# A change to a kernel

A Trainium2 kernel in raw Bass for eight cores. Each change is traced through the code before it is run; then its result is given, and at the end why.

## The inputs

The reference program's inputs, by name, type and shape, before any split over the cores:

~~~text
L0_attn_x: float32 [8, 256, 256]
L0_attn_wq: float32 [256, 2048]
L0_attn_wk: float32 [256, 2048]
L0_attn_wv: float32 [256, 2048]
L0_attn_conv_q: float32 [4, 2048]
L0_attn_conv_k: float32 [4, 2048]
L0_attn_conv_v: float32 [4, 2048]
L0_attn_wfa: float32 [256, 128]
L0_attn_wfb: float32 [128, 16]
L0_attn_wb: float32 [256, 16]
L0_attn_wga: float32 [256, 128]
L0_attn_wgb: float32 [128, 2048]
L0_attn_a_log: float32 [16]
L0_attn_dt_bias: float32 [16]
L0_attn_o_norm_w: float32 [128]
L0_attn_wo: float32 [2048, 256]
L0_attn_ln1_w: float32 [256]
L0_attn_ln2_w: float32 [256]
L0_attn_w_gate: float32 [256, 1024]
L0_attn_w_up: float32 [256, 1024]
L0_attn_w_down: float32 [1024, 256]
L0_ffn_router_w: float32 [256, 8]
L0_ffn_Wa: float32 [8, 256, 128]
L0_ffn_Wb: float32 [8, 128, 256]
~~~

## The kernel

This version passes the check below. Parts that the changes do not touch are left out, as marked.

~~~python
from contextlib import ExitStack
import concourse.bass as bass
from concourse import mybir
F32 = mybir.dt.float32
F32R = mybir.dt.float32r
U32 = mybir.dt.uint32
ALU = mybir.AluOpType
ACT = mybir.ActivationFunctionType
AX = mybir.AxisListType
LOG_EXP = "natural_log_exp_and_others"
SILU = "silu_and_others"
CORES = 8
P = 128
T, D = 256, 256
KT = D // P
TT_ = T // P
H, DH = 16, 128
TAPS = 4
NE, RANK = 8, 128
PAIRS = NE // 2
LOW, INNER = 128, 1024
NM = INNER // P
GM = 3
PER = 2
UNITS = H // PER
CH = PER * TT_
N = CH * P
WSLOTS = 4
OSLOTS = 2
SUB = 32
SUBS = P // SUB
BATCH = 2
BATCHES = UNITS // BATCH
POOL_SUMS = 6
INVERT_STEPS = 10
SHARE = (0, 0, 9, 11)
ROUND_STEPS = ((2, 7, 0, 0), (0, 3, 2, 2), (0, 1, 3, 0))
FAR_BATCH = 2
BLOCKS = BATCH * CH * SUBS
SETS = P // BLOCKS
WIDE = SUB // SETS
YSLOTS = 4
EPS = 1e-6
LN_EPS = 1e-5
FAR = -30720.0
def wait(eng, sem, value):
    if value > 0:
        eng.wait_ge(sem, value)
def spread(ap, shape, axis=2):
    return ap.unsqueeze(axis).to_broadcast(shape)
class Semaphores:
    def __init__(self, nc, ctx):
        self.nc, self.all = nc, {}
        ctx.callback(self.release)
    def __call__(self, name):
        if name not in self.all:
            self.all[name] = self.nc.alloc_semaphore(name=name)
        return self.all[name]
    def release(self):
        self.nc.clear_and_free_semaphores(list(self.all.values()))
        self.nc.all_engine_barrier()
class Tiles:
    pass
class Steps:
    def __init__(self, sem):
        self.sem, self.count = sem, 0
    def next(self):
        self.count += 1
        return self.sem, 1
    def wait(self, eng):
        eng.wait_ge(self.sem, self.count)
def three_products(nc, out, left, right, halves, first=True, last=True, right_low=None, **more):
    passes = [(a, b, k) for a, b in ((0, 0), (1, 0), (0, 1)) for k in range(halves)]
    for i, (a, b, k) in enumerate(passes):
        if right_low and (b, k) == (1, 0):
            nc.tensor.wait_ge(*right_low)
        done = nc.tensor.matmul(out, left(a, k), right(b, k), start=(first and i == 0),
                                stop=(last and i == len(passes) - 1), **more)
    return done
def by_chunk(x):
    return x.rearrange("p (c i) -> p c i", c=CH)
def half(ap, second):
    return ap.rearrange("p (b c) i -> p b c i", c=TT_)[:, :, second, :]
def by_tile(bank):
    return bank[:].rearrange("p (t d) -> p t d", t=TT_)
def allocate(nc, ctx):
    def sb(name, shape, dt=F32):
        place[name] = -(-nc.sbuf_base // 32) * 32
        return ctx.enter_context(nc.sbuf_tensor(name, shape, dt))
    def rounded(name, room, at, shape):
        return nc.alloc_sbuf_tensor_at(name, shape, F32R, offset=place[room] + 4 * at)[:]
    place = {}
# ... lines 93 to 112 left out
    g.both = sb("both", [P, TT_])
# ... lines 114 to 123 left out
    g.hit1 = sb("hit1", [P, TT_, NE])
    g.hits = sb("hits", [P, TT_, NE])
    g.chosen = sb("chosen", [P, TT_, NE])
    g.comb = sb("comb", [P, TT_, NE])
    g.z = sb("z", [P, TT_, H])
    g.zb = sb("zb", [P, TT_, H])
    g.az = sb("az", [P, TT_, H])
    g.ez = sb("ez", [P, TT_, H])
    g.lz = sb("lz", [P, TT_, H])
    g.ezb = sb("ezb", [P, TT_, H])
    g.softplus = sb("softplus", [P, TT_, H])
    g.decay = sb("decay", [P, H, TT_])
    g.ezb1 = sb("ezb1", [P, TT_, H])
    g.ssq = sb("u_ssq", [P, UNITS * CH])
    g.k2 = sb("u_k2", [P, UNITS * CH])
    g.q2sum = sb("u_q2sum", [P, UNITS * CH])
    g.rk = sb("u_rk", [P, UNITS * CH])
    g.cs = sb("u_cs", [P, UNITS * CH])
    g.cq = sb("u_cq", [P, UNITS * CH])
    g.lnk = sb("u_lnk", [P, UNITS * CH])
    g.nk = sb("u_nk", [P, UNITS * CH])
    g.so = sb("u_so", [P, UNITS * CH])
    g.eo = sb("u_eo", [P, UNITS * CH])
    g.lno = sb("u_lno", [P, UNITS * CH])
    g.fo = sb("u_fo", [P, UNITS * CH])
    g.ident = sb("ident", [P, P])
    g.ident_r = sb("ident_r", [P, P], F32R)
    g.upto = sb("upto", [P, P])
    g.after = sb("after", [P, P])
    g.far_r = sb("far_r", [P, P], F32R)
    g.iota = sb("iota", [P, NE])
    g.fence = sb("fence", [P, 4])
    g.ln1 = sb("ln1", [P, KT])
    g.ln2 = sb("ln2", [P, KT])
    g.onorm = sb("onorm", [P, 1])
    room = sb("experts_or_gates", [P, UNITS * N])
    g.wa = room[:, 0:KT * NE * RANK].rearrange("p (k e r) -> p k e r", k=KT, e=NE)
    g.wb = room[:, KT * NE * RANK:].rearrange("p (e d) -> p e d", e=NE)
    g.gT = room[:].rearrange("p (u n) -> p u n", u=UNITS)
    g.router = sb("router", [P, KT, NE])
    room = sb("projections_or_mlp", [P, WSLOTS * 3 * KT * PER * DH])
    g.wqkv = room[:].rearrange("p (s c k n) -> p s c k n", s=WSLOTS, c=3, k=KT)
    g.w_gate = room[:, 0:KT * INNER].rearrange("p (k n) -> p k n", k=KT)
    g.w_up = room[:, KT * INNER:2 * KT * INNER].rearrange("p (k n) -> p k n", k=KT)
    g.w_down = room[:, 2 * KT * INNER:].rearrange("p (m n) -> p m n", m=NM)
    g.wgb = sb("wgb", [LOW, WSLOTS, PER * DH])
    g.wo = sb("wo", [P, OSLOTS, PER, D])
# ... lines 171 to 216 left out
    g.O = by_chunk(g.conv[2][:])
    g.OG = g.xnT[:].rearrange("p k t -> p (k t)")
    g.og_parts = [rounded("og_hi", "experts_or_gates", 0, [P, UNITS, N]), rounded("og_lo", "Pt", 0, [P, UNITS, N])]
    g.wo_hi = rounded("wo_hi", "qT", 0, [P, UNITS, PER, D])
    g.wo_lo = rounded("wo_lo", "wo", 0, [P, OSLOTS, PER, D])
    g.second = g.hc[0]
    g.act_g = g.conv[0:2]
    g.act_m = g.hc
    g.act_hi = [rounded(f"act_hi{i}", "vT", i * N, [P, N]) for i in range(2)]
    g.act_lo = [rounded(f"act_lo{i}", "vT", (2 + i) * N, [P, N]) for i in range(2)]
    g.h_parts = [rounded(f"h2_{part}", room, 0, [P, KT, T]) for part, room in (("hi", "hT"), ("lo", "xnT"))]
    size, low = KT * INNER, "projections_or_mlp"
    g.gate_parts = [rounded("gate_hi", "Lb", 0, [P, KT, INNER]), rounded("gate_lo", low, 0, [P, KT, INNER])]
    g.up_parts = [rounded("up_hi", "Lt", 0, [P, KT, INNER]), rounded("up_lo", low, size, [P, KT, INNER])]
    g.down_parts = [rounded("down_hi", "Lt", size, [P, NM, D]), rounded("down_lo", low, 2 * size, [P, NM, D])]
    size, low = KT * NE * RANK, "experts_or_gates"
    g.wa_parts = [rounded("wa_hi", "kT", 0, [P, KT, NE, RANK]), rounded("wa_lo", low, 0, [P, KT, NE, RANK])]
    g.wb_parts = [rounded("wb_hi", "kT", size, [P, NE, D]), rounded("wb_lo", low, size, [P, NE, D])]
    g.xn_parts = [rounded(f"xnT_{part}", "qT", i * N, [P, KT, T]) for i, part in enumerate(("hi", "lo"))]
    g.hidden = [[rounded(f"hidden{p}_hi", "qT", (2 + p) * N, [P, N]),
                 rounded(f"hidden{p}_lo", "vT", (UNITS // 2 + p) * N, [P, N])] for p in range(PAIRS)]
    g.bank = [ctx.enter_context(nc.psum_tensor(f"bank{i}", [P, N], F32)) for i in range(8)]
    return g
def ffn_load(sp, g, S, d):
    for e in range(0, NE, 2):
        for k in range(KT):
            sp.dma_start(g.wa[:, k, e:e + 2], d["Wa"][e:e + 2, k * P:(k + 1) * P, :].rearrange("e p r -> p e r")
                         ).then_inc(S(f"experts_in{e}"), 16)
        sp.dma_start(g.wb[:, e:e + 2], d["Wb"][e:e + 2].rearrange("e r d -> r e d")).then_inc(S(f"experts_in{e}"), 16)
def stats_vector(nc, dve, g, S, n, x, who, stats, mv):
    for t in range(TT_):
        last = nc.vector.bn_stats(stats[:, t, :], x[:, t, :])
    last.then_inc(*g.v.next())
    g.v.wait(dve)
    nc.vector.memset(g.fence[:, 0:1], 0.0)
    for t in range(TT_):
        last = nc.vector.bn_aggr(mv[:, t, :], stats[:, t, :])
    last.then_inc(S(who + "_mv"), 1)
VECTOR_SPLITS = [(0, 0), (0, 1), (1, 0), (1, 1), (3, 0)]
POOL_SPLITS = [(2, 0), (2, 1), (3, 1)]
SCALAR_HIGHS = [(0, 0), (0, 1)] + POOL_SPLITS
def expert_parts(g, p, second):
    if second:
        return g.wb[:, 2 * p:2 * p + 2], [x[:, 2 * p:2 * p + 2] for x in g.wb_parts]
    return g.wa[:, :, 2 * p:2 * p + 2], [x[:, :, 2 * p:2 * p + 2] for x in g.wa_parts]
def experts_ready(pe, S, n, p, second):
    if n == 0 and (p, second) in VECTOR_SPLITS:
        pe.wait_ge(S("vector_split"), VECTOR_SPLITS.index((p, second)) + 1)
    elif n == 0:
        pe.wait_ge(S("experts_split"), POOL_SPLITS.index((p, second)) + 1)
    else:
        pe.wait_ge(S("experts_split"), len(POOL_SPLITS) + 2 * p + second + 1)
DOWN_BANKS = (2, 4)
def down_bank(g, n, e):
    return g.bank[4 + e % DOWN_BANKS[n]]
def ffn_vector(nc, dve, g, S, n, x, out):
    def split(p, second):
        w, parts = expert_parts(g, p, second)
        if (p, second) in SCALAR_HIGHS:
            dve.wait_ge(S("experts_hi"), SCALAR_HIGHS.index((p, second)) + 1)
        else:
            dve.wait_ge(S(f"experts_in{2 * p}"), 16 * (KT + 1))
            nc.vector.tensor_copy(parts[0], w).then_inc(*g.v.next())
            g.v.wait(dve)
        nc.vector.tensor_tensor(parts[1], w, parts[0].bitcast(F32), ALU.subtract).then_inc(S("vector_split"), 1)
    stats_vector(nc, dve, g, S, n, x, "f", g.f_stats, g.f_mv)
    dve.wait_ge(S("rstd"), n + 1)
    for t in range(TT_):
        last = nc.vector.tensor_scalar(g.xn[:, t, :], x[:, t, :], g.f_mv[:, t, 0:1], g.rstd[:, t:t + 1], ALU.subtract,
                                       ALU.mult)
# ... lines 287 to 296 left out
    nc.vector.tensor_tensor(g.xn_parts[1], g.bank[0][:].rearrange("p (k t) -> p k t", k=KT),
                            g.xn_parts[0].bitcast(F32), ALU.subtract).then_inc(S("xn_lo"), 1)
    nc.vector.tensor_copy(g.xnT[:], g.bank[0][:].rearrange("p (k t) -> p k t", k=KT)).then_inc(S("xnT"), 1)
    if n == 0:
# ... lines 301 to 308 left out
        last = nc.vector.max(g.top[:, t, :], g.logits[:, t, :])
# ... lines 310 to 314 left out
        last = nc.vector.max_index(g.topi[:, t, :], g.top[:, t, :], g.logits[:, t, :])
# ... lines 316 to 344 left out
    for e in range(NE):
        dve.wait_ge(S("down"), n * NE + e + 1)
        for t in range(TT_):
            if e > 0:
                dve.wait_ge(S("weighed"), (n * NE + e - 1) * TT_ + t + 1)
            nc.vector.scalar_tensor_tensor(
                out=out[:, t, :], in0=down_bank(g, n, e)[:, t * D:(t + 1) * D], scalar=g.comb[:, t, e:e + 1],
                in1=(x if e == 0 else out)[:, t, :], op0=ALU.mult, op1=ALU.add).then_inc(S("weighed"), 1)
        if n == 0 and e == NE // 2:
            taps_vector(nc, dve, g, S)
def taps_vector(nc, dve, g, S):
    dve.wait_ge(S("conv_T"), 1)
    for c in range(3):
        last = nc.vector.tensor_copy(g.taps[:, c * TAPS:(c + 1) * TAPS, :],
                                     g.bank[7][:, c * TAPS * H:(c + 1) * TAPS * H].rearrange("p (t h) -> p t h", t=TAPS))
    last.then_inc(S("taps_T"), 1)
def ffn_scalar(nc, act, g, S, n):
    def high_part(p, second):
        w, parts = expert_parts(g, p, second)
        act.wait_ge(S(f"experts_in{2 * p}"), 16 * (KT + 1))
        nc.scalar.activation(parts[0], w, ACT.Copy).then_inc(S("experts_hi"), 1)
    act.wait_ge(S("f_mv"), n + 1)
    nc.scalar.activation(g.lnv[:], g.f_mv[:, :, 1], ACT.Ln, bias=LN_EPS).then_inc(*g.a.next())
# ... lines 368 to 372 left out
    act.wait_ge(S("xT"), n + 1)
    nc.scalar.activation(g.xn_parts[0].rearrange("p k t -> p (k t)"), g.bank[0][:], ACT.Copy).then_inc(S("xn_hi"), 1)
    if n == 0:
        high_part(2, 0)
# ... lines 377 to 381 left out
    def hidden(p):
        act.wait_ge(S("up"), n * PAIRS + p + 1)
        wait(act, S("hc_lo"), n * PAIRS + p - 1)
        nc.scalar.activation(g.hc[p % 2][:], g.bank[2 + p % 2][:], ACT.Copy)
        nc.scalar.activation(g.hidden[p][0], g.bank[2 + p % 2][:], ACT.Copy).then_inc(S("hc"), 1)
    hidden(0)
    act.wait_ge(S("diff2"), n + 1)
# ... lines 389 to 393 left out
def ffn_tensor(nc, pe, g, S, n):
# ... lines 395 to 401 left out
    def up(p):
        if p == 0:
            pe.wait_ge(S("xn_hi"), n + 1)
        experts_ready(pe, S, n, p, 0)
        wait(pe, S("hc"), n * PAIRS + p - 1)
        for i in range(2):
            last = three_products(nc, g.bank[2 + p % 2][:, i * T:(i + 1) * T],
                                  lambda part, k: g.wa_parts[part][:, k, 2 * p + i, :],
                                  lambda part, k: g.xn_parts[part][:, k, :], KT,
                                  right_low=(S("xn_lo"), n + 1) if p == i == 0 else None)
        last.then_inc(S("up"), 1)
    def down(p):
        experts_ready(pe, S, n, p, 1)
        pe.wait_ge(S("hc"), n * PAIRS + p + 1)
        pe.wait_ge(S("hc_lo"), n * PAIRS + p + 1)
        for i in range(2):
            e = 2 * p + i
            wait(pe, S("weighed"), (n * NE + max(e - DOWN_BANKS[n] + 1, 0)) * TT_)
            for t in range(TT_):
                last = three_products(nc, down_bank(g, n, e)[:, t * D:(t + 1) * D],
                                      lambda part, k: g.hidden[p][part][:, i * T + t * P:i * T + (t + 1) * P],
                                      lambda part, k: g.wb_parts[part][:, e, :], 1)
            last.then_inc(S("down"), 1)
# ... lines 425 to 433 left out
    for p in range(PAIRS):
# ... lines 435 to 437 left out
        if n == 0 and p == 1:
            taps_tensor(nc, pe, g, S)
def hidden_low(nc, pool, g, S, n, p):
    pool.wait_ge(S("hc"), n * PAIRS + p + 1)
    nc.gpsimd.tensor_tensor(g.hidden[p][1], g.hc[p % 2][:], g.hidden[p][0].bitcast(F32), ALU.subtract
                            ).then_inc(S("hc_lo"), 1)
def ffn_pool(nc, pool, g, S, n):
    def split(p, second):
        w, parts = expert_parts(g, p, second)
        if n == 0:
            pool.wait_ge(S("experts_hi"), SCALAR_HIGHS.index((p, second)) + 1)
        else:
            pool.wait_ge(S(f"experts_in{2 * p}"), (n + 1) * 16 * (KT + 1))
            nc.gpsimd.tensor_copy(parts[0], w).then_inc(*g.p.next())
            g.p.wait(pool)
        nc.gpsimd.tensor_tensor(parts[1], w, parts[0].bitcast(F32), ALU.subtract).then_inc(S("experts_split"), 1)
    if n == 0:
        split(2, 0)
# ... lines 456 to 474 left out
        last = nc.vector.tensor_scalar(g.res[:, t, :], g.x1[:, t, :], g.a_mv[:, t, 0:1], g.rstd2[:, t:t + 1],
                                       ALU.subtract, ALU.mult)
# ... lines 477 to 481 left out
        last = nc.vector.tensor_scalar(g.xn[:, t, :], g.x1[:, t, :], g.a_mv[:, t, 0:1], g.both[:, t:t + 1],
                                       ALU.subtract, ALU.mult)
# ... lines 484 to 500 left out
def beta_vector(nc, dve, g, S):
    dve.wait_ge(S("ezb"), 1)
    nc.vector.tensor_scalar(g.ezb1[:], g.ezb[:], 1.0, None, ALU.add).then_inc(*g.v.next())
    g.v.wait(dve)
    nc.vector.reciprocal(g.beta[:].rearrange("p h t -> p t h"), g.ezb1[:]).then_inc(S("beta"), 1)
    dve.wait_ge(S("eg"), 1)
    nc.vector.tensor_scalar(g.neg_eg[:], g.eg[:], -1.0, None, ALU.mult)
def gates_scalar(nc, act, g, S):
# ... lines 509 to 520 left out
        last = nc.scalar.activation(g.hT[:, k, :], g.bank[0][:, k * T:(k + 1) * T], ACT.Copy, scale=g.ln1[:, k:k + 1])
    last.then_inc(S("hT"), 1)
    act.wait_ge(S("low"), 1)
    nc.scalar.activation(g.fa[:], g.bank[6][:, 0:T], ACT.Copy).then_inc(S("fa"), 1)
def gate_functions(nc, act, g, S):
    act.wait_ge(S("z"), 1)
    nc.scalar.activation(g.az[:], g.z[:], ACT.Abs).then_inc(*g.a.next())
    g.a.wait(act)
    nc.scalar.activation(g.ez[:], g.az[:], ACT.Exp, scale=-1.0).then_inc(*g.a.next())
    g.a.wait(act)
    nc.scalar.activation(g.lz[:], g.ez[:], ACT.Ln, bias=1.0).then_inc(S("lz"), 1)
    act.wait_ge(S("zb"), 1)
    nc.scalar.activation(g.ezb[:], g.zb[:], ACT.Exp).then_inc(S("ezb"), 1)
def warm(nc, g, products, bank=7):
    for _ in range(products):
        nc.tensor.matmul(g.bank[bank][:, 0:P], g.ident[:], g.ident[:], start=True, stop=True)
def taps_tensor(nc, pe, g, S):
    pe.wait_ge(S("conv_in"), 48)
    for c in range(3):
        last = nc.tensor.transpose(g.bank[7][:, c * TAPS * H:(c + 1) * TAPS * H], g.conv_rows[:, c, :],
                                   g.ident[0:TAPS * H, 0:TAPS * H])
    last.then_inc(S("conv_T"), 1)
# ... lines 543 to 554 left out
    for w, bank in ((g.wfa, 6), (g.wga, 5)):
# ... lines 556 to 558 left out
def gate_products(nc, pe, g, S):
    for t in range(TT_):
        for k in range(KT):
            nc.tensor.matmul(g.bank[4][:, (TT_ + t) * H:(TT_ + t + 1) * H], g.hT[:, k, t * P:(t + 1) * P],
                             g.wbeta[:, k, :], start=(k == 0), stop=(k == KT - 1))
    pe.wait_ge(S("fa"), 1)
    for t in range(TT_):
        last = nc.tensor.matmul(g.bank[4][:, t * H:(t + 1) * H], g.fa[:, t * P:(t + 1) * P], g.wfb[:], start=True,
                                stop=True)
    last.then_inc(S("gates"), 1)
def decay_sums(nc, pe, g, S):
    pe.wait_ge(S("g"), 1)
    nc.tensor.matmul(g.bank[4][:, P:P + H * TT_], g.upto[:], g.decay[:].rearrange("p h t -> p (h t)"), start=True,
                     stop=True).then_inc(S("sums"), 1)
def decay_matrix(nc, pe, g, S, u):
    if u == 0:
        pe.wait_ge(S("gateT"), 1)
        pe.wait_ge(S("taps_T"), 1)
    pe.wait_ge(S("gm"), u + 1)
    wait(pe, S("Pt"), u - 1)
    bank = g.bank[6 + u % 2]
    nc.tensor.matmul(bank[:], g.after[:], g.gm[u % GM], start=True, stop=False)
    nc.tensor.matmul(bank[:], g.ident_r[:], spread(g.far_r[:, :], [P, CH, P], 1), start=False, stop=True
                     ).then_inc(S("D"), 1)
def sub(q):
    return slice(q * SUB, (q + 1) * SUB)
UP, LOW_HALF = slice(0, 2 * SUB), slice(2 * SUB, P)
def turn_inverses(nc, pe, g, S, u):
    pe.wait_ge(S(f"y_in{u % YSLOTS}"), (u // YSLOTS + 1) * 16 * SUBS)
    wait(pe, S("Y"), u)
    for c in range(CH):
        last = nc.tensor.transpose(g.bank[1][:, c * P:(c + 1) * P], g.Y[u % YSLOTS][:, c, :], g.ident[:])
    last.then_inc(S("YT"), 1)
def merge_pairs(nc, pe, g, S, a):
    pe.wait_ge(S("TT"), a + 1)
    for c in range(CH):
        for q in (0, 2):
            last = nc.tensor.matmul(g.bank[1][sub(q + 1), c * SUB:(c + 1) * SUB], g.Lt[sub(q), a, c, sub(q + 1)],
                                    g.TT[sub(q), c, sub(q)], start=True, stop=True,
                                    tile_position=(q * SUB, (q + 1) * SUB))
    last.then_inc(S("F"), 1)
def turn_values(nc, pe, g, S, a):
    wait(pe, S("Vn"), a)
    for j in range(CH):
        last = nc.tensor.transpose(g.bank[0][:, j * P:(j + 1) * P], g.vT[:, a, j * P:(j + 1) * P], g.ident[:])
    last.then_inc(S("VT"), 1)
def finish_pairs(nc, pe, g, S, a):
    Y, bM = g.Y[a % YSLOTS], g.bank[1]
    pe.wait_ge(S("F1"), a + 1)
    for c in range(CH):
        for q in (0, 2):
            nc.tensor.matmul(bM[sub(q), c * SUB:(c + 1) * SUB], g.F1[sub(q + 1), c, :], Y[sub(q + 1), c, sub(q + 1)],
                             start=True, stop=True, tile_position=((q + 1) * SUB, q * SUB))
        last = nc.tensor.matmul(bM[sub(1), (CH + c) * SUB:(CH + c + 1) * SUB], Y[sub(1), c, sub(1)],
                                g.F1[sub(1), c, :], start=True, stop=True, tile_position=(SUB, SUB))
    last.then_inc(S("X"), 1)
def merge_halves(nc, pe, g, S, a):
    pe.wait_ge(S("merged"), a + 1)
    for c in range(CH):
        last = nc.tensor.matmul(g.bank[1][LOW_HALF, c * 2 * SUB:(c + 1) * 2 * SUB], g.Lt[UP, a, c, LOW_HALF],
                                g.TT[UP, c, UP], start=True, stop=True, tile_position=(0, 2 * SUB))
    last.then_inc(S("F'"), 1)
def finish_halves(nc, pe, g, S, a):
    pe.wait_ge(S("F2"), a + 1)
    for c in range(CH):
        last = nc.tensor.matmul(g.bank[1][UP, c * 2 * SUB:(c + 1) * 2 * SUB], g.F2[LOW_HALF, c, :],
                                g.Y[a % YSLOTS][LOW_HALF, c, LOW_HALF], start=True, stop=True,
                                tile_position=(2 * SUB, 0))
    last.then_inc(S("X'"), 1)
def copy_inverses(nc, act, g, S, u):
    act.wait_ge(S("YT"), u + 1)
    wait(act, S("F'"), u)
    nc.scalar.activation(g.TT[:], by_chunk(g.bank[1][:]), ACT.Copy).then_inc(S("TT"), 1)
def copy_pairs(nc, act, g, S, a):
    act.wait_ge(S("F"), a + 1)
    for q in (1, 3):
        last = nc.scalar.activation(g.F1[sub(q)], g.bank[1][sub(q), 0:CH * SUB].rearrange("p (c i) -> p c i", c=CH),
                                    ACT.Copy)
    last.then_inc(S("F1"), 1)
def copy_merged(nc, act, g, S, a):
    act.wait_ge(S("X"), a + 1)
    for q in (0, 2):
        nc.scalar.activation(g.Y[a % YSLOTS][sub(q), :, sub(q + 1)],
                             g.bank[1][sub(q), 0:CH * SUB].rearrange("p (c i) -> p c i", c=CH), ACT.Copy, scale=-1.0)
    nc.scalar.activation(g.TT[sub(1), :, sub(0)],
                         g.bank[1][sub(1), CH * SUB:2 * CH * SUB].rearrange("p (c i) -> p c i", c=CH),
                         ACT.Copy, scale=-1.0).then_inc(S("merged"), 1)
def copy_lower_half(nc, act, g, S, a):
    act.wait_ge(S("F'"), a + 1)
    nc.scalar.activation(g.F2[LOW_HALF], g.bank[1][LOW_HALF, 0:CH * 2 * SUB].rearrange("p (c i) -> p c i", c=CH),
                         ACT.Copy).then_inc(S("F2"), 1)
def copy_halves(nc, act, g, S, a):
    act.wait_ge(S("X'"), a + 1)
    nc.scalar.activation(g.Y[a % YSLOTS][UP, :, LOW_HALF],
                         g.bank[1][UP, 0:CH * 2 * SUB].rearrange("p (c i) -> p c i", c=CH), ACT.Copy, scale=-1.0
                         ).then_inc(S("Y"), 1)
def cols(u):
    return slice(u * CH, (u + 1) * CH)
VECTOR_TAPS = (3, 3, 2)
def taps_done(u, c, steps=None):
    return u * sum(VECTOR_TAPS) + sum(VECTOR_TAPS[:c]) + (VECTOR_TAPS[c] if steps is None else steps)
# ... lines 660 to 674 left out
    def norm_sums(u):
        dve.wait_ge(S("k2"), u + 1)
        nc.vector.tensor_scalar(g.ssq[:, cols(u)], g.k2[:, cols(u)], EPS, None, ALU.add).then_inc(S("ssq"), 1)
    def norm_inverse(u):
        dve.wait_ge(S("ssq"), u + 1)
        nc.vector.reciprocal(g.rk[:, cols(u)], g.ssq[:, cols(u)]).then_inc(*g.v.next())
    def norm_beta(u):
        g.v.wait(dve)
        nc.vector.tensor_tensor(g.cs[:, cols(u)], g.rk[:, cols(u)],
                                g.beta[:].rearrange("p h t -> p (h t)")[:, cols(u)], ALU.mult).then_inc(*g.v.next())
    def lower(u):
        dve.wait_ge(S("KK"), u + 1)
        g.v.wait(dve)
        dve.wait_ge(S("Pt"), u + 1)
        for j in range(CH):
            last = nc.vector.scalar_tensor_tensor(
                out=g.Lt[:, u, j, :], in0=g.bank[5][:, j * P:(j + 1) * P], scalar=g.cs[:, u * CH + j:u * CH + j + 1],
                in1=g.Pt[:, u, j, :], op0=ALU.mult, op1=ALU.mult)
        last.then_inc(S("Lt"), 1)
    def scores(u):
        dve.wait_ge(S("KQ"), u + 1)
        dve.wait_ge(S("Kd"), u + 1)
        dve.wait_ge(S("Lt"), u + 1)
        nc.vector.tensor_tensor(g.Pt[:, u], by_chunk(g.bank[6][:]), g.Pt[:, u], ALU.mult).then_inc(S("QK"), 1)
# ... lines 699 to 727 left out
def front_scalar(nc, act, g, S):
    def tap(u, c):
        act.wait_ge(S("qkv"), 3 * u + c + 1)
        wait(act, S("qkv_silu"), 3 * (u - 1) + c + 1)
        for s, room in ((0, g.conv[c]), (1, g.second))[:TAPS - VECTOR_TAPS[c]]:
            if s:
                act.wait_ge(S("second_blank"), 1)
                wait(act, S("v_sum"), u)
            for hh in range(PER):
                at = hh * T
                last = nc.scalar.activation(room[:, at + s:at + T], g.bank[c][:, at:at + T - s], ACT.Copy,
                                            scale=g.taps[:, c * TAPS + TAPS - 1 - s, u * PER + hh:u * PER + hh + 1])
        last.then_inc(S("tap"), 1)
    def silu(u, c):
        if c < 2:
            act.wait_ge(S("taps"), taps_done(u, c))
        else:
            act.wait_ge(S("v_sum"), u + 1)
        nc.scalar.activation((g.qT, g.kT, g.vT)[c][:, u, :], g.conv[c][:], ACT.Silu).then_inc(S("qkv_silu"), 1)
    def squares(u, bank, ready, room, sums, done):
        act.wait_ge(S(ready), u + 1)
        for j in range(CH):
            last = nc.scalar.activation(room[:, j, :], bank[:, j * P:(j + 1) * P], ACT.Square,
                                        accum_out=sums[:, u * CH + j:u * CH + j + 1])
        last.then_inc(S(done), 1)
    def keys(u):
        act.wait_ge(S("Pt"), u + 1)
        for i in range(PER):
            j = i * TT_
            last = nc.scalar.activation(g.Kd[:, u, i, :], g.bank[3][:, j * P:(j + 1) * P], ACT.Copy,
                                        scale=g.Pt[:, u, j, P - 1:P])
        last.then_inc(S("Kd"), 1)
    def decays(u):
        act.wait_ge(S("D"), u + 1)
        nc.scalar.activation(g.Pt[:, u], by_chunk(g.bank[6 + u % 2][:]), ACT.Exp).then_inc(S("Pt"), 1)
    def square_room(u):
        return by_chunk(g.gT[:, u, :]) if u < UNITS - 1 else by_chunk(g.conv[2][:])
    def gate(u):
        act.wait_ge(S("gate"), u + 1)
        wait(act, S("q2s"), u + (u < UNITS - 1))
        nc.scalar.activation(g.gT[:, u, :], g.bank[7][:], ACT.Silu).then_inc(S("gT"), 1)
    act.wait_ge(S("taps_T"), 1)
    tap(0, 0)
# ... lines 771 to 808 left out
def front_tensor(nc, pe, g, S):
    def project(u, c):
        pe.wait_ge(S(f"unit_in{u % WSLOTS}"), (u // WSLOTS + 1) * 64)
        wait(pe, S("taps"), taps_done(u - 1, c))
        for hh in range(PER):
            for k in range(KT):
                last = nc.tensor.matmul(g.bank[c][:, hh * T:(hh + 1) * T],
                                        g.wqkv[:, u % WSLOTS, c, k, hh * DH:(hh + 1) * DH], g.hT[:, k, :],
                                        start=(k == 0), stop=(k == KT - 1))
        last.then_inc(S("qkv"), 1)
    def turn(u, bank, x, name):
        for j in range(CH):
            last = nc.tensor.transpose(bank[:, j * P:(j + 1) * P], x[:, u, j * P:(j + 1) * P], g.ident[:])
        last.then_inc(S(name), 1)
    def products(u, bank, x, name):
        for j in range(CH):
            at = slice(j * P, (j + 1) * P)
            last = nc.tensor.matmul(bank[:, at], g.kT[:, u, at], x[:, u, at], start=True, stop=True)
        last.then_inc(S(name), 1)
    def gate(u):
        wait(pe, S("gT"), u)
        for hh in range(PER):
            last = nc.tensor.matmul(g.bank[7][:, hh * T:(hh + 1) * T], g.wgb[:, u % WSLOTS, hh * DH:(hh + 1) * DH],
                                    g.gateT[:], start=True, stop=True)
        last.then_inc(S("gate"), 1)
# ... lines 834 to 881 left out
def lb_slot(z):
    return z % 3
def vector_steps(z):
    return 2 * sum(SHARE[:z + 1])
def pool_steps(z):
    return 2 * sum(SUB - 1 - x for x in SHARE[:z + 1])
def invert(eng, ops, own, outer, g, S, z, j):
# ... lines 889 to 894 left out
    shape = [P, width, SUB - 1 - j]
    terms = outer[:, 0:shape[1] * shape[2]].rearrange("b (x i) -> b x i", x=width)
    wait(eng, own.sem, own.count)
    ops.tensor_tensor(terms, spread(Lb[:, j, j + 1:], shape, 1), spread(Y[:, 0:width, j], shape), ALU.mult
                      ).then_inc(*own.next())
    own.wait(eng)
    ops.tensor_tensor(Y[:, 0:width, j + 1:], Y[:, 0:width, j + 1:], terms, ALU.subtract).then_inc(*own.next())
SPLIT_UNITS = UNITS - 2
def back_vector(nc, dve, g, S):
    turns = [(z, j) for z in range(BATCHES) for j in range(SHARE[z])]
    steps = Steps(S("vector_inv"))
    def some_steps(r, part):
        if r < len(ROUND_STEPS):
            for _ in range(min(ROUND_STEPS[r][part], len(turns))):
                invert(dve, nc.vector, steps, g.outer[1], g, S, *turns.pop(0))
    def add_projected(p, hh):
        dve.wait_ge(S("proj"), p + 1 + (hh if p == UNITS - 1 else 0))
        dve.wait_ge(S("fo"), p + 1)
        wait(dve, S("added"), p * PER + hh)
        for t in range(TT_):
            j = hh * TT_ + t
            last = nc.vector.scalar_tensor_tensor(
                out=g.res[:, t, :], in0=g.bank[6 + hh][:, t * D:(t + 1) * D],
                scalar=g.fo[:, p * CH + j:p * CH + j + 1], in1=g.res[:, t, :], op0=ALU.mult, op1=ALU.add)
            if t == TT_ - 1 or (p, hh) == (UNITS - 1, PER - 1):
                last.then_inc(S("added"), 1)
    for r in range(UNITS + 3):
        a, b, o, p = r, r - 1, r - 2, r - 3
        if 0 <= b < UNITS:
            dve.wait_ge(S("W0"), b + 1)
            wait(dve, S("Om"), b - 1)
            nc.vector.tensor_tensor(half(g.U[b % 2], 0), half(by_chunk(g.bank[2][:]), 0),
                                    spread(g.cs[:, cols(b)].rearrange("p (b c) -> p b c", c=TT_)[:, :, 0],
                                           [P, PER, DH]), ALU.mult).then_inc(S("U0"), 1)
        if 0 <= p < UNITS:
            add_projected(p, 0)
            if o != UNITS - 1:
                add_projected(p, 1)
        if 0 <= o < UNITS:
            dve.wait_ge(S("OT"), o + 1)
            dve.wait_ge(S("gT"), o + 1)
            wait(dve, S("proj"), o)
            nc.vector.scalar_tensor_tensor(out=g.OG, in0=g.bank[5][:], scalar=g.onorm[:, 0:1], in1=g.gT[:, o, :],
                                           op0=ALU.mult, op1=ALU.mult).then_inc(S("OG"), 1)
        some_steps(r, 0)
        if a < UNITS:
            dve.wait_ge(S("VT"), a + 1)
            dve.wait_ge(S("nk"), 1)
            wait(dve, S("W1"), a - 1)
            nc.vector.tensor_tensor(g.Vn[a % 2], by_chunk(g.bank[0][:]),
                                    spread(g.nk[:, cols(a)], [P, CH, DH]), ALU.mult).then_inc(S("Vn"), 1)
        some_steps(r, 1)
        if 0 <= b < UNITS:
            dve.wait_ge(S("KS"), b + 1)
            for j in (1, 3):
                last = nc.vector.scalar_tensor_tensor(
                    out=g.Vn[b % 2][:, j, :], in0=g.bank[3][:, j * DH:(j + 1) * DH],
                    scalar=g.neg_eg[:, b * CH + j:b * CH + j + 1], in1=g.Vn[b % 2][:, j, :], op0=ALU.mult, op1=ALU.add)
            last.then_inc(S("R1"), 1)
        if 0 <= o < SPLIT_UNITS:
            dve.wait_ge(S("split_high"), 2 * o + 2)
            nc.vector.tensor_tensor(g.og_parts[1][:, o, :], g.OG, g.og_parts[0][:, o, :].bitcast(F32), ALU.subtract
                                    ).then_inc(S("split_low"), 1)
        if 0 <= b < UNITS:
            dve.wait_ge(S("W1"), b + 1)
            nc.vector.tensor_tensor(half(g.U[b % 2], 1), half(by_chunk(g.bank[2][:]), 1),
                                    spread(g.cs[:, cols(b)].rearrange("p (b c) -> p b c", c=TT_)[:, :, 1],
                                           [P, PER, DH]), ALU.mult).then_inc(S("U1"), 1)
        if 0 <= o < UNITS:
            dve.wait_ge(S("so"), o + 1)
            dve.wait_ge(S("cq"), 1)
            nc.vector.scalar_tensor_tensor(out=g.eo[:, cols(o)], in0=g.so[:, cols(o)], scalar=1.0 / DH,
                                           in1=g.cq[:, cols(o)], op0=ALU.mult, op1=ALU.add).then_inc(S("eo"), 1)
        if o == UNITS - 1:
            add_projected(p, 1)
        if r == 0:
            dve.wait_ge(S("q2s"), UNITS)
            nc.vector.tensor_scalar(g.cq[:], g.q2sum[:], EPS, float(DH) * EPS, ALU.add, ALU.mult).then_inc(S("cq"), 1)
        some_steps(r, 2)
        if 0 <= b < SPLIT_UNITS:
            dve.wait_ge(S("split_high"), 2 * b + 1)
            nc.vector.tensor_tensor(g.wo_lo[:, b % OSLOTS], g.wo[:, b % OSLOTS], g.wo_hi[:, b].bitcast(F32), ALU.subtract
                                    ).then_inc(S("split_low"), 1)
        if 0 <= b < UNITS:
            dve.wait_ge(S("Om"), b + 1)
            dve.wait_ge(S("QSo"), b + 1)
            wait(dve, S("OT"), b)
            wait(dve, S("so"), b)
            nc.vector.tensor_tensor(g.O, by_chunk(g.bank[4][:]), g.QS[:], ALU.add).then_inc(S("O"), 1)
        some_steps(r, 3)
def key_lengths(nc, act, g, S):
    nc.scalar.preload_act_table_set(LOG_EXP)
    act.wait_ge(S("ssq"), UNITS)
    nc.scalar.activation(g.lnk[:], g.ssq[:], ACT.Ln).then_inc(*g.a.next())
    g.a.wait(act)
    nc.scalar.activation(g.nk[:], g.lnk[:], ACT.Exp, scale=0.5).then_inc(S("nk"), 1)
def back_scalar(nc, act, g, S):
    for r in range(1, UNITS + 2):
        a, b, o = r, r - 1, r - 2
        if a < UNITS:
            copy_pairs(nc, act, g, S, a)
        if a < UNITS:
            copy_merged(nc, act, g, S, a)
        if 0 <= b < UNITS:
            act.wait_ge(S("S"), b + 1)
            nc.scalar.activation(g.St[:], half(by_chunk(g.bank[2][:]), 1), ACT.Copy).then_inc(S("St"), 1)
        if a < UNITS:
            copy_lower_half(nc, act, g, S, a)
        if 0 <= o < SPLIT_UNITS:
            act.wait_ge(S("OG"), o + 1)
            nc.scalar.activation(g.og_parts[0][:, o, :], g.OG, ACT.Copy).then_inc(S("split_high"), 1)
        if 0 <= o < UNITS:
            act.wait_ge(S("O"), o + 1)
            for j in range(CH):
                last = nc.scalar.activation(g.vT[:, o, j * P:(j + 1) * P], g.O[:, j, :], ACT.Square,
                                            accum_out=g.so[:, o * CH + j:o * CH + j + 1])
            last.then_inc(S("so"), 1)
        if 0 <= b < UNITS:
            act.wait_ge(S("QSm"), b + 1)
            wait(act, S("O"), b)
            act.wait_ge(S("QS_blank"), 1)
            for j in (1, 3):
                last = nc.scalar.activation(g.QS[:, j, :], g.bank[4][:, j * DH:(j + 1) * DH], ACT.Copy,
                                            scale=g.eg[:, b * CH + j:b * CH + j + 1])
            last.then_inc(S("QSo"), 1)
        if a < UNITS:
            copy_halves(nc, act, g, S, a)
        if 0 <= b < SPLIT_UNITS:
            act.wait_ge(S(f"wo_in{b % OSLOTS}"), (b // OSLOTS + 1) * 16)
            nc.scalar.activation(g.wo_hi[:, b], g.wo[:, b % OSLOTS], ACT.Copy).then_inc(S("split_high"), 1)
        if a + 1 < UNITS:
            copy_inverses(nc, act, g, S, a + 1)
# ... lines 1027 to 1031 left out
def back_tensor(nc, pe, g, S):
    bW, bS, bO = g.bank[2], g.bank[3], g.bank[4]
    def project(o, hh):
        pe.wait_ge(S(f"wo_in{o % OSLOTS}"), (o // OSLOTS + 1) * 16)
        pe.wait_ge(S("OG"), o + 1)
        wait(pe, S("added"), (o - 1) * PER + hh + 1 if o else 0)
        if o == 0:
            pe.wait_ge(S("gT"), UNITS)
            pe.wait_ge(S("QK"), UNITS)
        if o < SPLIT_UNITS:
            pe.wait_ge(S("split_low"), 2 * o + 2)
        for t in range(TT_):
            j = hh * TT_ + t
            out = g.bank[6 + hh][:, t * D:(t + 1) * D]
            if o < SPLIT_UNITS:
                last = three_products(nc, out, lambda part, k: g.og_parts[part][:, o, j * P:(j + 1) * P],
                                      lambda part, k: (g.wo_hi[:, o], g.wo_lo[:, o % OSLOTS])[part][:, hh, :], 1)
# ... lines 1049 to 1054 left out
    for r in range(1, UNITS + 2):
# ... lines 1056 to 1065 left out
        if read:
            pe.wait_ge(S("O"), o + 1)
            wait(pe, S("OG"), o)
            for j in range(CH):
                last = nc.tensor.transpose(g.bank[5][:, j * P:(j + 1) * P], g.O[:, j, :], g.ident[:])
# ... lines 1071 to 1094 left out
            for x, bank, sem in ((g.kT, bS, "KS"), (g.qT, bO, "QSm")):
# ... lines 1096 to 1130 left out
        last = nc.vector.tensor_scalar(g.xn[:, t, :], g.res[:, t, :], g.rms2[:, t:t + 1], None, ALU.mult)
# ... lines 1132 to 1151 left out
def mlp_scalar(nc, act, g, S):
    for t in range(TT_):
        act.wait_ge(S("added"), UNITS * PER + t)
        last = nc.scalar.activation(g.act_g[0][:, t * D:(t + 1) * D], g.res[:, t, :], ACT.Square,
                                    accum_out=g.ms[:, t:t + 1])
# ... lines 1157 to 1166 left out
    for p in range(NM // 2 + 1):
# ... lines 1168 to 1171 left out
        if p > 0:
            act.wait_ge(S("act_m"), p)
            wait(act, S("mdown"), p - 2)
            nc.scalar.activation(g.act_hi[(p - 1) % 2], g.act_m[(p - 1) % 2][:], ACT.Copy).then_inc(S("act_hi"), 1)
    nc.scalar.preload_act_table_set(LOG_EXP)
def mlp_tensor(nc, pe, g, S):
# ... lines 1178 to 1185 left out
    def up(p):
        for w, bank, sem, used in ((g.gate_parts, 1, "mgate", "silu"), (g.up_parts, 3, "mup", "act_m")):
            wait(pe, S(used), p - 1)
            if p == 0:
                pe.wait_ge(S("mlp_split"), 1 if w is g.gate_parts else 2)
            for i in range(2):
                m = 2 * p + i
                last = three_products(nc, g.bank[bank + p % 2][:, i * T:(i + 1) * T],
                                      lambda part, k: w[part][:, k, m * P:(m + 1) * P],
                                      lambda part, k: g.h_parts[part][:, k, :], KT,
                                      right_low=(S("h2_lo"), KT) if p == i == 0 and w is g.gate_parts else None)
            last.then_inc(S(sem), 1)
    for p in range(min(2, NM // 2)):
        up(p)
    for p in range(NM // 2):
        if p + 2 < NM // 2:
            up(p + 2)
        if p == 0:
            pe.wait_ge(S("mlp_split"), 3)
        pe.wait_ge(S("act_hi"), p + 1)
        pe.wait_ge(S("act_lo"), p + 1)
        for i in range(2):
            m = 2 * p + i
            for t in range(TT_):
                last = three_products(nc, g.bank[5][:, t * D:(t + 1) * D],
                                      lambda part, k: (g.act_hi, g.act_lo)[part][p % 2][:, i * T + t * P:
                                                                                       i * T + (t + 1) * P],
                                      lambda part, k: g.down_parts[part][:, m, :], 1, first=(m == 0 and t == 0),
                                      last=(m == NM - 1), skip_group_check=True)
        last.then_inc(S("mdown"), 1)
    warm(nc, g, 15)
def split_mlp(nc, pool, g, S):
    for w, parts, units in ((g.w_gate, g.gate_parts, 0), (g.w_up, g.up_parts, UNITS // 2),
                            (g.w_down, g.down_parts, UNITS)):
        pool.wait_ge(S("mlp_in"), 48)
        wait(pool, S("F'"), units)
        nc.gpsimd.tensor_copy(parts[0], w).then_inc(*g.p.next())
        g.p.wait(pool)
        nc.gpsimd.tensor_tensor(parts[1], w, parts[0].bitcast(F32), ALU.subtract).then_inc(S("mlp_split"), 1)
SMALL_LOADS = 4 + 2 + 2 * KT + 1
def program(nc, d):
    with ExitStack() as ctx:
        S = Semaphores(nc, ctx)
        g = allocate(nc, ctx)
        g.v, g.a, g.p = Steps(S("vector_step")), Steps(S("scalar_step")), Steps(S("pool_step"))
        block = ctx.enter_context(nc.Block())
        out_rows = d["out"].rearrange("(t p) d -> p t d", p=P)
        @block.sync
        def _(sp):
            sp.dma_start(g.x[:], d["x"].rearrange("(t p) d -> p t d", p=P)).then_inc(S("x_in"), 16)
            sp.dma_start(g.router[:], d["router_w"].rearrange("(k p) e -> p k e", p=P)).then_inc(S("router_in"), 16)
            ffn_load(sp, g, S, d)
            for dst, src in ((g.wfa, d["wfa"]), (g.wga, d["wga"]), (g.wbeta, d["wb"])):
                sp.dma_start(dst[:], src.rearrange("(k p) n -> p k n", p=P)).then_inc(S("small_in"), 16)
            sp.dma_start(g.wfb[:], d["wfb"]).then_inc(S("small_in"), 16)
            for dst, src in ((g.a_log, d["a_log"]), (g.dtb, d["dt_bias"])):
                sp.dma_start(dst[:], src.rearrange("(a h) -> a h", a=1).to_broadcast([P, H])).then_inc(S("small_in"), 16)
            for dst, src in ((g.ln1, d["ln1_w"]), (g.ln2, d["ln2_w"])):
                for k in range(KT):
                    sp.dma_start(dst[:, k:k + 1], src[k * P:(k + 1) * P].rearrange("(p a) -> p a", a=1)
                                 ).then_inc(S("small_in"), 16)
            sp.dma_start(g.onorm[:], d["o_norm_w"].rearrange("(p a) -> p a", a=1)).then_inc(S("small_in"), 16)
            for c, src in enumerate((d["conv_q"], d["conv_k"], d["conv_v"])):
                sp.dma_start(g.conv_rows[:, c, :], src.rearrange("t (h p) -> (t h) p", p=P)).then_inc(S("conv_in"), 16)
            def load_front(u):
                n = slice(u * PER * DH, (u + 1) * PER * DH)
                for c, w in enumerate((d["wq"], d["wk"], d["wv"])):
                    sp.dma_start(g.wqkv[:, u % WSLOTS, c], w[:, n].rearrange("(k p) n -> p k n", p=P)
                                 ).then_inc(S(f"unit_in{u % WSLOTS}"), 16)
            def load_gate(u):
                sp.dma_start(g.wgb[:, u % WSLOTS, :], d["wgb"][:, u * PER * DH:(u + 1) * PER * DH]
                             ).then_inc(S(f"unit_in{u % WSLOTS}"), 16)
            def load_out(u):
                sp.dma_start(g.wo[:, u % OSLOTS], d["wo"][u * PER * DH:(u + 1) * PER * DH, :].rearrange(
                    "(h p) n -> p h n", p=P)).then_inc(S(f"wo_in{u % OSLOTS}"), 16)
# ... lines 1261 to 1269 left out
            def blocks_out(u):
                sp.wait_ge(S("Lt"), u + 1)
                for s in range(SUBS):
                    sp.dma_start(Ld[u // BATCH, s, u % BATCH].rearrange("c r x -> r c x"),
                                 g.Lt[s * SUB:(s + 1) * SUB, u, :, s * SUB:(s + 1) * SUB]
                                 ).then_inc(S(f"l_out{u // BATCH % 2}"), 16)
            def blocks_in(z):
                sp.wait_ge(S(f"l_out{z % 2}"), (z // 2 + 1) * 16 * SUBS * BATCH)
                if lb_slot(z) == FAR_BATCH:
                    sp.wait_ge(S("D"), UNITS)
                elif z > FAR_BATCH:
                    sp.wait_ge(S("inv"), pool_steps(lb_slot(z)))
                for k in range(SETS):
                    sp.dma_start(g.Lb[lb_slot(z)][k * BLOCKS:(k + 1) * BLOCKS], l_flat[z]
                                 ).then_inc(S(f"lb_in{lb_slot(z)}"), 16)
            def inverses_out(z):
                sp.wait_ge(S("inv"), pool_steps(z))
                for k in range(SETS):
                    sp.dma_start(y_flat[z].rearrange("b (m k) i -> k b m i", k=SETS)[k],
                                 g.Yb[k * BLOCKS:(k + 1) * BLOCKS, z]).then_inc(S(f"y_out{z % 2}"), 16)
            def inverses_in(u):
                sp.wait_ge(S(f"y_out{u // BATCH % 2}"), (u // BATCH // 2 + 1) * 16 * SETS)
                sp.wait_ge(S("blank"), 1)
                wait(sp, S("W1"), u - YSLOTS + 1)
                for s in range(SUBS):
                    sub = slice(s * SUB, (s + 1) * SUB)
                    sp.dma_start(g.Y[u % YSLOTS][sub, :, sub], Yd[u // BATCH, s, u % BATCH].rearrange("c r x -> r c x")
                                 ).then_inc(S(f"y_in{u % YSLOTS}"), 16)
            def load_next_front(u):
                sp.wait_ge(S("qkv"), 3 * (u - WSLOTS) + 3)
                load_front(u)
                sp.wait_ge(S("gate"), u - WSLOTS + 1)
                load_gate(u)
            def load_next_out(u):
                sp.wait_ge(S("proj"), u - OSLOTS + 1)
                load_out(u)
# ... lines 1306 to 1333 left out
            for u in range(5, UNITS):
                load_next_out(u)
            sp.wait_ge(S("OG"), UNITS)
            ffn_load(sp, g, S, d)
            for t in range(TT_):
# ... lines 1339 to 1341 left out
        @block.gpsimd
        def _(pool):
            nc.gpsimd.memset(g.ident[:], 0.0).then_inc(*g.p.next())
            nc.gpsimd.memset(g.upto[:], 1.0).then_inc(*g.p.next())
            nc.gpsimd.memset(g.mask[:, 0, :], 1.0).then_inc(*g.p.next())
            nc.gpsimd.memset(g.mask[:, 1, :], 0.0).then_inc(*g.p.next())
            g.p.wait(pool)
            nc.gpsimd.affine_select(out=g.ident[:], in_=g.ident[:], compare_op=ALU.not_equal, fill=1.0, base=0,
                                    pattern=[[-1, P]], channel_multiplier=1).then_inc(S("masks"), 1)
# ... lines 1351 to 1358 left out
            ffn_pool(nc, pool, g, S, 0)
            nc.gpsimd.memset(g.Yb[:], 0.0).then_inc(*g.p.next())
            g.p.wait(pool)
            for k in range(SETS):
                part = g.Yb[k * BLOCKS:(k + 1) * BLOCKS]
                nc.gpsimd.affine_select(out=part, in_=part, compare_op=ALU.not_equal, fill=1.0, base=k,
                                        pattern=[[0, BATCHES], [SETS, WIDE], [-1, SUB]], channel_multiplier=0
                                        ).then_inc(*g.p.next())
            g.p.wait(pool)
            for x in g.Y:
                last = nc.gpsimd.memset(x[:], 0.0)
            last.then_inc(S("blank"), 1)
            nc.gpsimd.memset(g.QS[:], 0.0).then_inc(S("QS_blank"), 1)
            def masked_decays(u):
                wait(pool, S("D"), u - GM + 1)
                nc.gpsimd.tensor_tensor(g.gm[u % GM], spread(g.upto[:, :], [P, CH, P], 1),
                                        spread(g.decay[:].rearrange("p h t -> p (h t)")[:, cols(u)], [P, CH, P]),
                                        ALU.mult).then_inc(S("gm"), 1)
            def sum_v(u):
                pool.wait_ge(S("taps"), taps_done(u, 2))
                nc.gpsimd.tensor_tensor(g.conv[2][:], g.conv[2][:], g.second[:], ALU.add).then_inc(S("v_sum"), 1)
            pool.wait_ge(S("down"), NE)
            nc.gpsimd.memset(g.second[:].rearrange("p (h t) -> p h t", h=PER)[:, :, 0:1], 0.0
                             ).then_inc(S("second_blank"), 1)
            pool.wait_ge(S("g"), 1)
            for u in range(UNITS):
                masked_decays(u)
# ... lines 1386 to 1396 left out
            split_mlp(nc, pool, g, S)
            pool.wait_ge(S("KS"), UNITS)
            ffn_pool(nc, pool, g, S, 1)
        @block.vector
        def _(dve):
            dve.wait_ge(S("x_in"), 16)
            ffn_masks(nc, dve, g, S)
            ffn_vector(nc, dve, g, S, 0, g.x, g.x1)
            gates_vector(nc, dve, g, S)
            front_vector(nc, dve, g, S)
            back_vector(nc, dve, g, S)
            mlp_vector(nc, dve, g, S)
            ffn_vector(nc, dve, g, S, 1, g.x2, g.x1)
        @block.scalar
        def _(act):
            nc.scalar.preload_act_table_set(LOG_EXP)
            ffn_scalar(nc, act, g, S, 0)
            gates_scalar(nc, act, g, S)
            front_scalar(nc, act, g, S)
            back_scalar(nc, act, g, S)
            mlp_scalar(nc, act, g, S)
            ffn_scalar(nc, act, g, S, 1)
        @block.tensor
        def _(pe):
            pe.wait_ge(S("masks"), 1)
            warm(nc, g, 10)
            ffn_tensor(nc, pe, g, S, 0)
            gates_tensor(nc, pe, g, S)
            pe.wait_ge(S("masks_r"), 1)
            front_tensor(nc, pe, g, S)
            back_tensor(nc, pe, g, S)
            mlp_tensor(nc, pe, g, S)
            ffn_tensor(nc, pe, g, S, 1)
def ffn_masks(nc, dve, g, S):
    dve.wait_ge(S("masks"), 4)
    nc.vector.tensor_copy(g.after[:], g.mask[:, 0, :])
    nc.vector.tensor_copy(g.far_r[:], g.mask[:, 1, :])
    nc.vector.tensor_copy(g.ident_r[:], g.ident[:]).then_inc(S("masks_r"), 1)
_INS = ['wq', 'wk', 'wv', 'conv_q', 'conv_k', 'conv_v', 'wfa', 'wfb', 'wb', 'wga', 'wgb', 'a_log', 'dt_bias',
        'o_norm_w', 'wo', 'ln1_w', 'ln2_w', 'w_gate', 'w_up', 'w_down']
_FFN_INS = ['router_w', 'Wa', 'Wb']
def kernel(**inputs):
# ... lines 1439 to 1444 left out
    for pre, names in (("L0_attn_", _INS), ("L0_ffn_", _FFN_INS)):
        for name in names:
            a = _np.ascontiguousarray(inputs[pre + name])
            shared[f"in_{name}_dram"] = a
            dram[name] = nc.dram_tensor(f"in_{name}_dram", a.shape, _mybir.dt.from_np(a.dtype),
                                        kind="ExternalInput").ap()
    x = _np.ascontiguousarray(inputs["L0_attn_x"])
    dram["x"] = nc.dram_tensor("in_x_dram", (T, D), F32, kind="ExternalInput").ap()
    dram["out"] = nc.dram_tensor("out_dram", (T, D), F32, kind="ExternalOutput").ap()
    for name in ("l_dram", "y_dram"):
        dram[name] = nc.dram_tensor(name, (BATCHES * BLOCKS * SUB, SUB), F32).ap()
# ... lines 1456 to 1459 left out
~~~

## The check

Each version is built for the chip and then run in the instruction-level simulator with its race detector on. The run must end, and the outputs must be finite and agree with the reference within bounds. A version can fail by a data race, a semaphore race, a deadlock, NaN or inf, wrong values, a read of memory that it has not written, or a refusal by the build. The simulator fills memory that was never written with NaN and refuses most reads of bytes that still belong to an earlier tile.

## Change 1, to the kernel above

~~~diff
--- before.py
+++ after.py
@@ -36,6 +36,8 @@
 SHARE = (0, 0, 9, 11)
 ROUND_STEPS = ((2, 7, 0, 0), (0, 3, 2, 2), (0, 1, 3, 0))
 FAR_BATCH = 2
+PIECES = 8
+PIECE = KT * INNER // PIECES
 BLOCKS = BATCH * CH * SUBS
 SETS = P // BLOCKS
 WIDE = SUB // SETS
@@ -142,7 +144,6 @@
     g.cq = sb("u_cq", [P, UNITS * CH])
     g.lnk = sb("u_lnk", [P, UNITS * CH])
     g.nk = sb("u_nk", [P, UNITS * CH])
-    g.so = sb("u_so", [P, UNITS * CH])
     g.eo = sb("u_eo", [P, UNITS * CH])
     g.lno = sb("u_lno", [P, UNITS * CH])
     g.fo = sb("u_fo", [P, UNITS * CH])
@@ -236,6 +237,7 @@
     g.hidden = [[rounded(f"hidden{p}_hi", "qT", (2 + p) * N, [P, N]),
                  rounded(f"hidden{p}_lo", "vT", (UNITS // 2 + p) * N, [P, N])] for p in range(PAIRS)]
     g.bank = [ctx.enter_context(nc.psum_tensor(f"bank{i}", [P, N], F32)) for i in range(8)]
+    g.so = g.bank[3][:, 0:UNITS * CH]
     return g
 def ffn_load(sp, g, S, d):
     for e in range(0, NE, 2):
@@ -934,8 +936,9 @@
             dve.wait_ge(S("OT"), o + 1)
             dve.wait_ge(S("gT"), o + 1)
             wait(dve, S("proj"), o)
-            nc.vector.scalar_tensor_tensor(out=g.OG, in0=g.bank[5][:], scalar=g.onorm[:, 0:1], in1=g.gT[:, o, :],
-                                           op0=ALU.mult, op1=ALU.mult).then_inc(S("OG"), 1)
+            nc.vector.scalar_tensor_tensor(out=g.bank[5][:] if o < SPLIT_UNITS else g.OG, in0=g.bank[5][:],
+                                           scalar=g.onorm[:, 0:1], in1=g.gT[:, o, :], op0=ALU.mult, op1=ALU.mult
+                                           ).then_inc(S("OG"), 1)
         some_steps(r, 0)
         if a < UNITS:
             dve.wait_ge(S("VT"), a + 1)
@@ -953,7 +956,7 @@
             last.then_inc(S("R1"), 1)
         if 0 <= o < SPLIT_UNITS:
             dve.wait_ge(S("split_high"), 2 * o + 2)
-            nc.vector.tensor_tensor(g.og_parts[1][:, o, :], g.OG, g.og_parts[0][:, o, :].bitcast(F32), ALU.subtract
+            nc.vector.tensor_tensor(g.og_parts[1][:, o, :], g.bank[5][:], g.og_parts[0][:, o, :].bitcast(F32), ALU.subtract
                                     ).then_inc(S("split_low"), 1)
         if 0 <= b < UNITS:
             dve.wait_ge(S("W1"), b + 1)
@@ -1002,7 +1005,7 @@
             copy_lower_half(nc, act, g, S, a)
         if 0 <= o < SPLIT_UNITS:
             act.wait_ge(S("OG"), o + 1)
-            nc.scalar.activation(g.og_parts[0][:, o, :], g.OG, ACT.Copy).then_inc(S("split_high"), 1)
+            nc.scalar.activation(g.og_parts[0][:, o, :], g.bank[5][:], ACT.Copy).then_inc(S("split_high"), 1)
         if 0 <= o < UNITS:
             act.wait_ge(S("O"), o + 1)
             for j in range(CH):
@@ -1215,13 +1218,19 @@
         last.then_inc(S("mdown"), 1)
     warm(nc, g, 15)
 def split_mlp(nc, pool, g, S):
+    def piece(x, i):
+        rows = "p k n -> p (k n)" if len(x.shape) == 3 else "p n -> p n"
+        return x.rearrange(rows)[:, i * PIECE:(i + 1) * PIECE]
     for w, parts, units in ((g.w_gate, g.gate_parts, 0), (g.w_up, g.up_parts, UNITS // 2),
                             (g.w_down, g.down_parts, UNITS)):
         pool.wait_ge(S("mlp_in"), 48)
         wait(pool, S("F'"), units)
-        nc.gpsimd.tensor_copy(parts[0], w).then_inc(*g.p.next())
-        g.p.wait(pool)
-        nc.gpsimd.tensor_tensor(parts[1], w, parts[0].bitcast(F32), ALU.subtract).then_inc(S("mlp_split"), 1)
+        for i in range(PIECES):
+            nc.gpsimd.tensor_copy(piece(parts[0], i), piece(w, i)).then_inc(*g.p.next())
+            g.p.wait(pool)
+            last = nc.gpsimd.tensor_tensor(piece(parts[1], i), piece(w, i), piece(parts[0], i).bitcast(F32),
+                                           ALU.subtract)
+        last.then_inc(S("mlp_split"), 1)
 SMALL_LOADS = 4 + 2 + 2 * KT + 1
 def program(nc, d):
     with ExitStack() as ctx:
~~~

### Trace

1. The diff in order:
 - `PIECES = 8`, `PIECE = 2 * 1024 / 8 = 256`, used in `split_mlp`.
 - The SBUF tile `u_so` ([P, 32] fp32, 128 bytes a partition) is removed.
 - `g.so` becomes `g.bank[3][:, 0:32]`, in PSUM.
 - `back_vector`: the OG product goes in place to bank 5 for `o < SPLIT_UNITS` (6), and to `g.OG` for o = 6, 7.
 - `back_vector`: the `split_low` subtraction reads bank 5.
 - `back_scalar`: the `split_high` copy reads bank 5.
 - `split_mlp`: each copy and subtraction is cut into 8 pieces; `mlp_split` is incremented by the last subtraction only.

2. Pieces. Can a view be wrong? The parts have shapes [P, 2, 1024], [P, 2, 1024] and [P, 8, 256], each 2048 columns flattened. Piece 0 is 0:256, piece 4 is 1024:1280, piece 7 is 1792:2048. All columns are covered once. `gate_lo` sits on `projections_or_mlp` at 0, the same bytes as `w_gate`; `up_lo` and `down_lo` match their sources too. Each subtraction therefore overwrites only its own input piece, and later copies read later pieces. The shapes and the coverage are right.

3. Does a subtraction read its high part early? `.then_inc(*g.p.next())` is followed by `g.p.wait(pool)` in each trip, so the subtraction starts after the whole copy. The first seven subtractions carry no increment, and the PE waits only on the eighth. The Trainium skill (GPSIMD reference) says that each core takes its instructions in order and that completion needs all eight cores. Each core has finished its own share of pieces 0 to 6 before piece 7. `mlp_split` still reaches 1, 2, 3, as `mlp_tensor` expects. That closes.

4. Bank 5, operands. The OG product has one PSUM tensor input (`g.bank[5][:]`) and `g.gT` in SBUF; the subtraction has bank 5 and `og_parts[0]` in SBUF. Neither has two PSUM tensors, and the outputs to PSUM are fp32. The in-place output has the same columns as its input. Legal.

5. Bank 5, reuse. Could the transposes of unit o+1 overwrite bank 5 before its readers finish? In `back_tensor`, the `read` branch does `pe.wait_ge(S("O"), o + 1)` and `wait(pe, S("OG"), o)`. Take o = 1, at round 3: it needs O at 2. `O` for unit 1 is issued by VectorE at the end of round 2 (b = 1). In that same round the subtraction of unit 0 comes earlier on the queue, behind `split_high` at 2, which the ScalarE copy provides. VectorE's queue is strict FIFO, so O at 2 comes after both readers. For o = 6 the last in-place unit, 5, is covered alike by O at 7. Between OG and `split_low` VectorE touches banks 0 and 3, so ScalarE's read of bank 5 has no rival from there. No fault here.

6. `g.OG` for o = 6 and 7. It is written at rounds 8 and 9; the lines of `project` for those units are left out, but this write keeps its destination and its `proj` wait. For earlier units the split parts are used, as `three_products` shows.

7. `g.so` in bank 3: who else uses that bank in the back phase? `bW, bS, bO = g.bank[2], g.bank[3], g.bank[4]`, and `(g.kT, bS, "KS")` makes the PE write it. VectorE reads it for R1: `in0=g.bank[3][:, j * DH:(j + 1) * DH]` with j in (1, 3), columns 128:256 and 384:512. The statistics are columns 0:32. If KS covers only j = 1, 3, no bytes overlap; the exact KS columns are in lines left out. The bank and all four quadrants are shared in any case, and the Trainium skill (PSUM) states that two engines on one bank and quadrant at once collide even at disjoint columns.

8. Is `so(o)` ordered with `R1(b)` in the same round? Take round 8: a = 8, b = 7, o = 6.
 ScalarE: `copy_pairs`, `copy_merged`, `copy_lower_half` are skipped (a = UNITS). It waits S at 8, copies St, skips the split (6 is not below 6), waits O at 7, then issues four Square activations with `accum_out=g.so[:, 24:28]`, into bank 3. Only afterwards does it wait for QSm.
 VectorE: W0, U0, the projected sums of p = 5 (needs `fo` 6, not `so` 7), OG for 6 behind OT at 7, no Vn, then `dve.wait_ge(S("KS"), 8)` and the R1 reads of bank 3. Its first wait on so of this unit is `dve.wait_ge(S("so"), o + 1)` before `eo`, which comes after R1.
 So R1 does not wait for so at 7. Does so(6) wait for R1(7)? Its gates are S at 8 and O at 7. O at 7 was issued in round 7. S at 8 comes from the first-chunk state matmul, before the St copy.

9. Could S at 8 already imply R1(7)? The PE lines for S are left out. R1 feeds W1, the second chunk, and KS, by its name and its place, takes the state that St holds, the product of S. For S to imply R1, the state would have to be issued after R1, but then St could not feed KS. On the printed lines nothing gives ScalarE a wait on R1 or KS before so: the `St` copy is followed directly by the Squares. The QSm wait that would follow KS stands later on the queue.

10. Earlier rounds, r = 3: a = 3, b = 2, o = 1. ScalarE also waits F' at 4 and OG at 2 before so(1). OG at 2 is issued by VectorE before R1(2), so it orders nothing against R1. F' depends on `merged`, ScalarE's own; its place on the PE queue relative to KS and W1 is left out. Those rounds may be ordered by it, but round 8 has neither wait.

11. PE against ScalarE: after St at 8 the PE can run KS into bank 3 while the Squares write their sums there. Only the omitted KS lines could add a wait on so; none of the printed PE lines has one. This is the same bank in the same stretch of time.

12. Is the `eo` read safe? It waits so at o+1 and has `g.so` as its only PSUM input. The next KS follows VectorE's next U0, which is queued later. That read closes; `mup` on bank 3 follows the final residual, after `eo`. Removing 128 bytes of SBUF cannot exhaust space.

13. Weighing: the pieces and bank 5 hold. The move of `g.so` puts ScalarE's accumulator writes into a bank that the PE writes and VectorE reads with no wait between, plainest in round 8. The values would still be finite and the columns apart, so the expected failure is a PSUM bank conflict reported by the race detector. The left-out PE lines are the only thing that could order it.

Verdict before the run: it fails with a data race (chance of passing: 12 in 100).

### Result

The version failed with a data race.

~~~text
PsumBankConflict: PSUM bank conflict (core 0): Activation WRITE(bank3) and the earlier PE WRITE(bank3) both use PSUM bank 3, partitions 0-31, and nothing orders them: the earlier instruction is PE instruction #557 and engine Activation is only synchronized with PE instructions through #555.
Prior Instruction I-3372 :  PE Matmult out=[dt.float32@bank3_set+384:[[512, 128], [1, 128]]] in=[dt.float32@St_set+128:[[256, 128], [1, 128]], dt.float32@kT_set+896:[[4096, 128], [1, 128]]] start_tensor_calc=True stop_tensor_calc=True tile_size=(128, 128) tile_position=(0, 0)  update:S[KS]++1
Current Instruction I-2354 : ACT Activation wait:S[O]>=1 out=[dt.float32@vT_set:[[4096, 128], [1, 128]], dt.float32@bank3_set:[[512, 128], [1, 1]]] in=[dt.float32@conv2_set:[[512, 128], [1, 128]], 0, 1, 0] func=ActivationFunctionType.Square 
~~~

## Trying a fix

Step 11 found it. The earlier PE WRITE is KS, #557, at bank3+384; the Activation, known only through #555, is the unit-0 Square with accumulator output at bank3 column 0. The Squares need a wait on `R1`, which follows KS and also covers VectorE's read.

~~~diff
--- before.py
+++ after.py
@@ -1009,4 +1009,5 @@
         if 0 <= o < UNITS:
             act.wait_ge(S("O"), o + 1)
+            act.wait_ge(S("R1"), min(o + 2, UNITS))
             for j in range(CH):
                 last = nc.scalar.activation(g.vT[:, o, j * P:(j + 1) * P], g.O[:, j, :], ACT.Square,
~~~

`R1` at o + 2 follows this round's KS and VectorE's read; the cap serves the last unit. The next KS follows `U0`, behind `eo`. A cycle is the new risk, but R1 needs only ScalarE work queued before the Squares: KS precedes QSm, and ScalarE's later outputs already wait for QSm. Left-out PE lines could hide another access to bank 3, or a second fault; that is the smaller weight. Chance of passing: 86 in 100.

The patched version passed the check.

The run confirms that the `R1` wait orders the Squares of `back_scalar` behind KS and VectorE's read, and that no cycle arises; the patched version was not run on a chip. It cures the fault and keeps the whole change. It gives up the overlap of the Squares with KS and the R1 update. That the next KS follows `U0`, and that no left-out line closes a cycle, were guesses at left-out PE lines when the forecast was written.

## Why change 1 failed

The Trainium skill's page on PSUM gives the deciding rule: engines are kept apart per bank and quadrant, not per address. Before the change `u_so` lay in SBUF, so the accumulator output touched no bank. A chip is at risk too: the page reports a collision, with the ScalarE write mostly dropped, when such writes overlap. This pair's overlap in time was not run on a chip.

The trace in hindsight. Steps 7 and 11 decided it, and both hold. The reported pair is of step 11's kind, in round 2 rather than round 8. Step 8's pair, R1 against the Squares, is not named by the message, but it comes from the same alias and the patch orders it too.

Step 10 left earlier rounds open with "may be ordered by it"; the first result shows that KS and the Squares of round 2 are not, despite the waits on `F'`, `OG` and `O`.

Steps 7 to 12 leaned on left-out PE lines. The printed instruction confirms that KS reads `St` and writes the last 128 columns of the bank. The patched version keeps the pieces, the bank 5 edits and `g.so` in bank 3, and it passes, which supports steps 2 to 6 and step 12 in the simulator.

To carry over. When an accumulator output moves from SBUF into PSUM, check every other engine's access to that whole bank and its quadrants for a wait against it; disjoint columns do not separate them.
